# A change to a kernel

A Trainium2 kernel in raw Bass. Each change is traced through the code before it is run; then its result is given, and at the end why.

## The inputs

The reference program's inputs, by name, type and shape:

~~~text
L0_attn_hidden_states: float32 [8, 256, 256]
L0_attn_Wq: float32 [2048, 256]
L0_attn_Wk: float32 [8192, 256]
L0_attn_Wv: float32 [8192, 256]
L0_attn_conv_q: float32 [2048, 4]
L0_attn_conv_k: float32 [8192, 4]
L0_attn_conv_v: float32 [8192, 4]
L0_attn_Wf1: float32 [128, 256]
L0_attn_Wf2: float32 [2048, 128]
L0_attn_Wb: float32 [64, 256]
L0_attn_A_log: float32 [16]
L0_attn_dt_bias: float32 [2048]
L0_attn_Wg1: float32 [128, 256]
L0_attn_bg1: float32 [128]
L0_attn_Wg2: float32 [2048, 128]
L0_attn_bg2: float32 [2048]
L0_attn_onorm_w: float32 [128]
L0_attn_Wo: float32 [256, 2048]
L0_ffn_SU_ug: float32 [256]
L0_ffn_SU_dp: float32 [1024]
L0_ffn_Wscale_ug: float32 [2048]
L0_ffn_Wscale_dp: float32 [256]
L0_ffn_W_up: float32 [1024, 256]
L0_ffn_W_gate: float32 [1024, 256]
L0_ffn_W_down: float32 [256, 1024]
~~~

## The kernel

This version passes the check below. Parts that the changes do not touch are left out, as marked.

~~~python
from contextlib import ExitStack
import numpy as np
import concourse.bass as bass
from concourse import mybir
F32 = mybir.dt.float32
U32 = mybir.dt.uint32
ALU = mybir.AluOpType
ACT = mybir.ActivationFunctionType
P = 128
T = 256
D = 256
R = 4
# ... lines 13 to 18 stand in the diff
         (1, 30), (1, 31), (1, 32), (1, 33), (1, 34), (1, 35), (1, 36), (1, 37), (1, 1), (1, 2),
         (1, 4), (1, 5), (1, 7), (1, 8), (1, 10), (1, 11), (1, 13), (1, 14), (1, 16), (1, 17))
# ... lines 21 to 27 stand in the diff
    c = np.zeros((P, C_END), np.float32)
    r = np.arange(P)
    c[:, C_ID:C_ID + P] = np.eye(P)
    c[:, C_ONE:C_ONE + P] = 1.0
    had = np.array([[(-1.0) ** bin(i & j).count("1") for j in range(P)] for i in range(P)])
    c[:, C_HAD:C_HAD + P] = had
    c[:, C_RESET:C_RESET + 512] = (np.arange(512) % 32 != 0)[None]
    c[:, C_BD:C_BD + 32] = (r[:, None] // 32) == (np.arange(32)[None] // 8)
    ts, m = r % 8, (r % 32) // 8
    def mask(tokens, ok):
        out = np.zeros((P, 4, 5, len(tokens)), np.float32)
# ... lines 39 to 43 left out
    c[:, C_M0:C_M1] = mask((1, 3, 5, 7), lambda t, j: ts == t - 1)
    c[:, C_M1:C_M2] = mask((2, 3, 6, 7), lambda t, j: ts // 2 == t // 2 - 1)
    c[:, C_M2:C_SMALL] = mask((4, 5, 6, 7), lambda t, j: ts < 4)
    c[:, C_SMALL] = 1e-5
# ... lines 48 to 53 stand in the diff
    return c
class Stream:
    def __init__(self, e):
        self.e, self.stood = e, {}
    def wait_ge(self, sem, n):
        if n > self.stood.get(sem.name, 0):
            self.stood[sem.name] = n
            self.e.wait_ge(sem, n)
class Tiles:
    pass
def nth(s, per, j):
    return max(0, s * per + j + 1)
def every(s, per):
    return max(0, (s + 1) * per)
def build(nc, x, out, wkq, wv, wo, vec, wf1, wg1, wb, bg1, wu, wd, fvec, wsd, cst, B, H):
    NT = B * T // 512
    NS = NT * H
# ... lines 71 to 73 left out
    with ctx:
        def sem(name):
            return ctx.enter_context(nc.semaphore(name))
        def dram(name, shape):
            return nc.dram_tensor(name, shape, F32, kind="Internal").ap()
        x1_d = dram("x1_d", [TOK, D])
        x2_d = dram("x2_d", [TOK, D])
        xnT_d = dram("xnT_d", [NT, P, 2, 512])
        fg_d = dram("fg_d", [NT, P, 2, 512])
        beta_d = dram("beta_d", [TOK, H * R])
        wuh_d = dram("wuh_d", [P, 2, 2 * INTER])
        wdh_d = dram("wdh_d", [P, 8, D])
# ... lines 86 to 94 stand in the diff
        d_cst = sem("d_cst")
        s_phase = sem("s_phase")
        def by_tile(a):
            return a.rearrange("(n j p) d -> n p j d", j=4, p=P)
        def ffn_tiles(first):
# ... lines 100 to 102 left out
            def sb(name, shape):
                return tctx.enter_context(nc.sbuf_tensor(f"{name}{tag}", shape, F32))
# ... lines 105 to 114 left out
            f.xt = sb("xt", [P, 2, 4, D])
            f.xn = sb("xn", [P, 4, D])
            f.wuh = sb("wuh", [P, 2, 2 * INTER])
            f.wdh = sb("wdh", [P, 8, D])
            f.xT = sb("xT", [P, 2, 512])
            f.gs = sb("gs", [P, 2, 512])
            f.x1 = sb("x1", [P, 2, 4, D])
            f.hh = sb("hh", [P, 8, 512])
            if first:
                f.wut = sb("wut", [P, 2, 2 * INTER])
                f.wdt = sb("wdt", [P, 8, D])
                f.wsb = sb("wsb", [P, D])
# ... lines 127 to 135 left out
            f.d_wd, f.d_fv, f.d_low = (sem(f"d_{n}{tag}") for n in ("wd", "fv", "low"))
            f.d_wu, f.d_x, f.d_o, f.d_p = ([sem(f"d_{n}{tag}{i}") for i in range(2)] for n in ("wu", "x", "o", "p"))
            f.d_fold = sem(f"d_fold{tag}")
            f.s_s1, f.s_fly, f.s_mm, f.s_act, f.s_vec = (sem(f"s_{n}{tag}") for n in ("s1", "fly", "mm", "act", "vec"))
            f.s_ln, f.s_sd = ([sem(f"s_{n}{tag}{i}") for i in range(2)] for n in ("ln", "sd"))
# ... lines 141 to 170 left out
        def ffn_sync(e, f):
            w = Stream(e)
            r = Tiles()
            def load():
# ... lines 175 to 184 left out
                if NU:
                    w.wait_ge(a_k, every(NS - 1, 5))
# ... lines 187 to 193 left out
            def store(n):
# ... lines 195 to 197 left out
                e.dma_start(f.dst[n], f.x1[:, n % 2]).then_inc(f.d_o[n % 2], 16)
# ... lines 199 to 214 left out
        def ffn_sync_first(e, f, preload):
            w = Stream(e)
            r = ffn_sync(e, f)
            if f.first:
# ... lines 219 to 225 left out
                e.dma_start(cs[:, :], cst[:, 0:C_HAD]).then_inc(d_cst, 16)
# ... lines 227 to 244 left out
        def ffn_tensor(e, f):
            w = Stream(e)
            def mm(o, l, r, start, stop):
                return e.matmul(o, l, r, start=start, stop=stop, skip_group_check=True)
            def bank_for(*use):
                i = f.place[use]
                if f.prev[i] is not None:
                    w.wait_ge(*f.emptied[f.prev[i]])
                elif i < f.cut:
                    w.wait_ge(a_E, every(NS - 1, 8))
                    w.wait_ge(v_Pd, every(NS - 1, 16))
                return bank[f.at[i]]
# ... lines 257 to 267 left out
            def turn(what, n, count):
# ... lines 269 to 330 left out
        def ffn_scalar(e, f):
# ... lines 332 to 336 left out
            def deviation(n, count):
                w.wait_ge(d_cst, 16)
                w.wait_ge(f.s_ln[count], nth(n, 4, 1))
                e.activation(f.sd[:, 0:4], f.mv[:, :, 1], ACT.Sqrt, bias=eps_c).then_inc(f.s_sd[count], 1)
# ... lines 341 to 345 left out
            def fold_up(n):
                w.wait_ge(f.d_fv, 16)
                w.wait_ge(f.s_fly, 2 * n + 2)
                for a in range(2):
                    e.activation(f.wuh[:, a, 512 * n:512 * n + 512], full("wu", a, n)[:, :], ACT.Copy,
                                 scale=sug[:, a:a + 1]).then_inc(f.s_act, 1)
            def gate(n, k):
# ... lines 353 to 355 left out
                e.activation(f.gs[:, k % 2, :], full("gate", n, k)[:, :], ACT.Silu,
                             scale=f.s1[:, 8 + k:9 + k]).then_inc(f.s_act, 1)
            def low(n):
# ... lines 359 to 364 left out
                e.activation(f.fg[:, n % 2, 1, :], full("g", n, 0)[:, :], ACT.Identity,
                             bias=f.b1[:, 0:1]).then_inc(f.s_act, 1)
# ... lines 367 to 396 left out
        def ffn_vector(e, f):
# ... lines 398 to 402 left out
            def scales():
                w.wait_ge(f.d_fv, 16)
                e.scalar_tensor_tensor(out=f.s1[:, 0:8], in0=wsu, scalar=1.0 / 16, in1=sdp, op0=MUL, op1=MUL).then_inc(f.s_s1, 1)
                e.tensor_scalar(f.s1[:, 8:16], wsg, 1.0 / 16, None, MUL).then_inc(f.s_s1, 1)
            def fly_up(n):
                w.wait_ge(f.d_wu[n // 2], 32 if n < 2 else 16)
                c = slice(512 * n, 512 * n + 512)
                e.tensor_tensor(f.wut[:, 0, c], f.wuh[:, 0, c], f.wuh[:, 1, c], ADD).then_inc(f.s_fly, 1)
                e.tensor_tensor(f.wut[:, 1, c], f.wuh[:, 0, c], f.wuh[:, 1, c], SUB).then_inc(f.s_fly, 1)
            def fly_down(i, src, dst):
# ... lines 413 to 416 left out
                e.tensor_tensor(d4[:, :, 0], s4[:, :, 0], s4[:, :, 1], ADD).then_inc(f.s_fly, 1)
                e.tensor_tensor(d4[:, :, 1], s4[:, :, 0], s4[:, :, 1], SUB).then_inc(f.s_fly, 1)
            def fold_down():
                for a in range(8):
                    e.scalar_tensor_tensor(out=f.wdh[:, a, :], in0=full("wd", a, 0)[:, 0:D], scalar=1.0 / 64,
                                           in1=f.wsb[:, :], op0=MUL, op1=MUL).then_inc(f.s_vec, 1)
# ... lines 423 to 439 left out
            def up(n, k):
# ... lines 441 to 450 left out
                e.scalar_tensor_tensor(out=f.hh[:, k, :], in0=o[:, :], scalar=f.s1[:, k:k + 1],
                                       in1=f.gs[:, k % 2, :], op0=MUL, op1=MUL).then_inc(f.s_vec, 1)
            def down(n, j):
                if n >= 2:
                    w.wait_ge(f.d_o[n % 2], 16 * (n // 2))
                e.tensor_tensor(f.x1[:, n % 2, j, :], full("down", n, j)[:, 0:D], f.xt[:, n % 2, j, :],
                                ADD).then_inc(f.s_vec, 1)
# ... lines 458 to 506 left out
        def sb(name, shape):
            return tctx.enter_context(nc.sbuf_tensor(name, shape, F32))
# ... lines 509 to 513 left out
        rn = sb("rn", [P, 2, 512])
# ... lines 515 to 519 left out
        X = sb("X", [P, 4, 16, 5, 8])
        X0 = sb("X0", [P, 16, 60])
        KQ = sb("KQ", [P, 2, 64, 5, 8])
# ... lines 523 to 525 left out
        hon = sb("hon", [P, 1])
        sq = sb("sq", [P, 512])
        kdec = sb("kdec", [P, 4, P])
        Pd = sb("Pd", [P, 16, 5, 8])
        V = sb("V", [P, 2, 16, P])
        kexp = sb("kexp", [P, 2, 16, P])
        kdT = sb("kdT", [P, 2, 16, P])
        qn = sb("qn", [P, 2, 512])
        E = sb("E", [P, 2, 16, 3, 32])
# ... lines 535 to 540 left out
        kn = sb("kn", [P, R, 8])
# ... lines 542 to 544 left out
        sg = sb("sg", [P, 2, 512])
        egl = sb("egl", [P, 3, 16])
        Ztf = sb("Ztf", [P, 16, P])
        Zc = sb("Zc", [P, 16, 64])
        Ztc = sb("Ztc", [P, 16, 32])
        Ys = sb("Ys", [P, 8, 32])
        Rs = sb("Rs", [P, 2, P])
# ... lines 552 to 557 stand in the diff
        cw = vc[:, 0:H * 4 * NBLK]
        dtb = vc[:, H * 36:H * 37]
        bg2 = vc[:, H * 37:H * 38]
        alog = vc[:, H * 38:H * 39]
        onw = vc[:, H * 39:H * 39 + 1]
        x1 = sb("x1m", [P, 2, 4, D])
# ... lines 564 to 566 left out
        d_vc, d_fd, d_fe = (sem(f"d_{n}") for n in ("vc", "fd", "fe"))
        d_wk, d_wv, d_wo, d_xn = ([sem(f"d_{n}{i}") for i in range(2)] for n in ("wk", "wv", "wo", "xn"))
        d_lb, d_x1, d_x2 = ([sem(f"d_{n}{i}") for i in range(2)] for n in ("lb", "xr", "xs"))
        s_posa, s_zero = sem("s_posa"), sem("s_zero")
        p_k, p_v, p_gate, p_decay, p_norm = (sem(f"p_{n}") for n in ("k", "v", "gate", "decay", "norm"))
        p_turn, p_prod, p_vt = (sem(f"p_{n}") for n in ("turn", "prod", "vt"))
# ... lines 573 to 586 stand in the diff
            for p in range(-1, NS + 3):
                for what, j, back, s_emptied, per, place in order:
                    if 0 <= p - back < NS:
                        before[what, j, p - back] = k % count, latest[k % count]
                        latest[k % count] = s_emptied, nth(p - back, per, place)
                        k += 1
            return before
# ... lines 594 to 603 stand in the diff
        acc_use = turns([
            ("k", 2, 0, a_k, 5, 2), ("v", 0, 1, a_v, 4, 0), ("v", 1, 1, a_v, 4, 1),
            ("k", 3, 0, a_k, 5, 3), ("k", 4, 0, a_k, 5, 4), ("v", 2, 1, a_v, 4, 2),
            ("v", 3, 1, a_v, 4, 3), ("k", 0, -1, a_k, 5, 0), ("k", 1, -1, a_k, 5, 1),
# ... lines 608 to 610 left out
        def delta_sync(e, ffn):
# ... lines 612 to 620 left out
            def load_wo(s):
                w.wait_ge(p_out, every(s - 2, 2))
                e.dma_start(WO[:, s % 2, :], wo[s % H]).then_inc(d_wo[s % 2], 16)
# ... lines 624 to 640 left out
            def load_x1(n):
                w.wait_ge(d_x2[n % 2], 16 * (n // 2))
                e.dma_start(x1[:, n % 2], by_tile(x1_d)[n]).then_inc(d_x1[n % 2], 16)
# ... lines 644 to 664 left out
            for p in range(-1, NS + 3):
                s = p - 3
                if 0 <= s < NS:
# ... lines 668 to 670 left out
                    if h == H - 1:
                        w.wait_ge(v_out, every(s, 2))
                        e.dma_start(by_tile(x2_d)[n], x1[:, n % 2]).then_inc(d_x2[n % 2], 16)
# ... lines 674 to 701 left out
        def delta_tensor(e, ffn):
# ... lines 703 to 710 left out
            def mm(o, l, r, start=True, stop=True):
                return e.matmul(o, l, r, start=start, stop=stop, skip_group_check=True)
            def bank_for(what, j, s):
                i, emptied = bank_use[what, j, s]
                if emptied:
                    w.wait_ge(*emptied)
                return bank[i]
            def keys(xx):
                return xx[:, 0:R, :].rearrange("p i t -> p (i t)")
            def project_k(s, b):
# ... lines 721 to 725 left out
                o = bank_for("k", b, s)
                mm(o[:, :], WK[:, s % 2, b * P:(b + 1) * P], xnT[:, n % 2, 0, :], True, False)
                mm(o[:, :], WK[:, s % 2, (5 + b) * P:(6 + b) * P], xnT[:, n % 2, 1, :], False, True).then_inc(p_k, 1)
            def project_v(s, b):
# ... lines 730 to 734 left out
                o = bank_for("v", b, s)
                mm(o[:, :], WV[:, s % 2, b * P:(b + 1) * P], xnT[:, n % 2, 0, :], True, False)
                mm(o[:, :], WV[:, s % 2, (4 + b) * P:(5 + b) * P], xnT[:, n % 2, 1, :], False, True).then_inc(p_v, 1)
            def gate(s):
# ... lines 739 to 743 left out
                o = bank_for("gate", 0, s)
                mm(o[:, :], WV[:, s % 2, 8 * P:9 * P], fg[:, 1, :]).then_inc(p_gate, 1)
            def decay(s):
# ... lines 747 to 750 left out
                w.wait_ge(d_fd, 16 * (n + 1))
                o = bank_for("decay", 0, s)
                mm(o[:, :], WK[:, s % 2, 10 * P:11 * P], fg[:, 0, :]).then_inc(p_decay, 1)
# ... lines 754 to 762 stand in the diff
                o = bank_for("vturn", q, s)
                w.wait_ge(a_v, every(s, 4))
                for c in range(4):
                    ins = e.transpose(o[:, P * c:P * c + P], V[:, s % 2, 4 * q + c, :], ident)
                ins.then_inc(p_vt, 1)
            def turn(s, q):
                if not 0 <= s < NS:
                    return
                o = bank_for("turn", q, s)
# ... lines 772 to 775 left out
            def products(s, q, l):
                if not 0 <= s < NS:
                    return
                if l == 0:
                    w.wait_ge(v_Pd, nth(s, 16, 4 * q - 1))
                    w.wait_ge(a_E, nth(s, 8, 2 * q - 1))
                    w.wait_ge(g_X0, nth(s, 4, q))
                else:
                    w.wait_ge(v_X, nth(s, 16, 4 * q + l - 1))
                for ii in range(4):
                    gb = 4 * ii
                    o3 = bank[3][:, 120 * ii:120 * ii + 120].rearrange("p (g c) -> p g c", g=3)
                    for g in range(4):
                        o = bank[2][half(g), 100 * ii:100 * ii + 100]
                        xg = X[:, max(l - 1, 0), gb + g]
                        if l == 0:
                            ins = mm(o[:, 0:60], X0[:, gb + g, 0:32], X0[:, gb + g, :])
                        elif l == 1:
                            ins = mm(o[:, 60:80], keys(xg),
                                     xg.rearrange("p i (a c b) -> p (i a) c b", a=2, c=2)[:, :, 1, :])
                        elif l == 2:
                            ins = mm(o[:, 80:100], keys(xg), xg[:, :, 4:8])
                    for p in range(2):
                        if l == 3:
                            ins = mm(o3[64 * p:64 * p + 32, 2 * p, :], keys(X[:, 2, gb + 2 * p]),
                                     X[:, 2, gb + 2 * p + 1].rearrange("p i t -> p (i t)"))
# ... lines 802 to 805 left out
            def first(s, hb):
# ... lines 807 to 810 left out
                w.wait_ge(a_E, every(s, 8))
# ... lines 812 to 831 left out
            def third(s, hb):
# ... lines 833 to 835 left out
                for c in range(8):
                    u = 8 * hb + c
                    ins = mm(bank[4][64:128, 64 * c:64 * c + 64], E[0:64, s % 2, u, 1:3].rearrange("p g c -> p (g c)"),
                             Zc[0:64, u, :])
                ins.then_inc(p_inv[2], 1)
            def fourth(s, hb):
# ... lines 842 to 844 left out
                for c in range(8):
                    u = 8 * hb + c
                    ins = mm(bank[4][0:64, 64 * c:64 * c + 64], Y4[64:128, c, :], Ztf[64:128, u, 64:128])
                ins.then_inc(p_inv[3], 1)
            def rhs(s, hb, c):
# ... lines 850 to 855 left out
                else:
                    w.wait_ge(v_S, nth(s, 12, 2 * (c - 2) + hb))
                mm(bank[5 + hb][:, 0:P], kexp[:, s % 2, u, :], S[:, hb, c % 2, :]).then_inc(p_rhs, 1)
            def solve(s, hb, c):
# ... lines 860 to 864 left out
                else:
                    w.wait_ge(v_Rs, nth(s, 14, 2 * (c - 1) + hb))
                mm(bank[5 + hb][:, P:2 * P], Ztf[:, 8 * hb + c, :], Rs[:, hb, :]).then_inc(p_sol, 1)
            def update(s, hb, c):
                if not 0 <= s < NS:
                    return
                u = 8 * hb + c
                if c == 0:
# ... lines 873 to 879 stand in the diff
                o = bank[7][:, 32 * u:32 * u + 32]
                ins = mm(o, Us[:, hb, :], At[:, s % 2, u, :], True, c == 0)
                if c:
                    ins = mm(o, S[:, hb, c % 2, :], qn[:, s % 2, 32 * u:32 * u + 32], False, True)
                ins.then_inc(p_o, 1)
# ... lines 885 to 898 stand in the diff
                    ins = mm(b[:, D * j:D * j + D], o2[:, t0:t0 + P], WO[:, s % 2, :])
                ins.then_inc(p_out, 1)
            w.wait_ge(d_cst, 16)
            for p in range(-1, NS + 3):
# ... lines 903 to 907 left out
                turn(p - 2, 3)
# ... lines 909 to 1023 left out
        def delta_scalar(e, ffn):
# ... lines 1025 to 1032 left out
            def act(o, i, f, bias=0.0, scale=1.0):
                if f == ACT.Copy:
                    return e.activation(o, i, f, scale=scale)
                return e.activation(o, i, f, bias=bias, scale=scale)
# ... lines 1037 to 1041 left out
            def tap_k(s, b):
                if not 0 <= s < NS:
                    return
                w.wait_ge(p_k, nth(s, 5, b))
                c0 = ((s % H) * NBLK + b) * 4
                act(acc_for("k", b, s), bank[bank_use["k", b, s][0]][:, :], ACT.Copy,
                    scale=cw[:, c0 + 3:c0 + 4]).then_inc(a_tapk, 1)
            def tap_v(s, b):
# ... lines 1050 to 1053 left out
                act(acc_for("v", b, s), bank[bank_use["v", b, s][0]][:, :], ACT.Copy,
                    scale=cw[:, c0 + 3:c0 + 4]).then_inc(a_tapv, 1)
            def silu_k(s, b):
# ... lines 1057 to 1061 left out
                w.wait_ge(v_qn, every(s - 2, 1))
                w.wait_ge(v_ck, nth(s, 15, 3 * b + 2))
                av = acc[:, acc_use["k", b, s][0], :].rearrange("p (g t) -> p g t", t=8)
                act(KQ[:, s % 2, :, b, :], av, ACT.Silu).then_inc(a_k, 1)
            def silu_v(s, b):
                if not 0 <= s < NS:
                    return
                w.wait_ge(v_Rs, every(s - 2, 14))
                w.wait_ge(v_cv, nth(s, 12, 3 * b + 2))
                av = acc[:, acc_use["v", b, s][0], :].rearrange("p (g t) -> p g t", t=8)
                dst = V[:, s % 2].rearrange("p u (g i t) -> p (u g) i t", g=4, i=R)[:, :, b, :]
                act(dst, av, ACT.Silu).then_inc(a_v, 1)
            def gate_out(s):
                if not 0 <= s < NS:
# ... lines 1076 to 1082 stand in the diff
                if not 0 <= s < NS:
                    return
                h, r = s % H, rn[:, 0, :]
                if k == 0:
                    w.wait_ge(p_decay, every(s, 1))
                    w.wait_ge(a_F, every(s - 1, 12))
                    act(r, bank[bank_use["decay", 0, s][0]][:, :], ACT.Abs, bias=dtb[:, h:h + 1]).then_inc(a_decay, 1)
                if k == 1:
                    w.wait_ge(a_decay, nth(s, 3, 0))
                    act(r, r, ACT.Exp, scale=-1.0).then_inc(a_decay, 1)
                if k == 2:
                    w.wait_ge(a_decay, nth(s, 3, 1))
                    act(r, r, ACT.Ln, bias=one_c).then_inc(a_decay, 1)
            def above(s):
# ... lines 1097 to 1101 left out
                act(sp_t[:, :], bank[bank_use["decay", 0, s][0]][:, :], ACT.Relu, bias=dtb[:, h:h + 1]).then_inc(a_relu, 1)
            def square(s):
                if not 0 <= s < NS:
# ... lines 1105 to 1121 stand in the diff
                if k == 0:
                    w.wait_ge(v_n2, every(s, 1))
                    w.wait_ge(v_knT, every(s - 1, 1))
                    act(kn[:, :, :].rearrange("p i t -> p t i"), Cn[:, :, :], ACT.Ln, scale=float(2 ** LN_SHIFT)).then_inc(a_kn, 1)
                else:
                    w.wait_ge(a_kn, nth(s, 2, 0))
                    act(kn[:, :, :], kn[:, :, :], ACT.Exp, scale=0.5, bias=unshift_c).then_inc(a_kn, 1)
            def turned_v(s, q):
# ... lines 1130 to 1132 left out
                act(V[:, s % 2, 4 * q:4 * q + 4, :].rearrange("p n d -> p (n d)"),
                    bank[bank_use["vturn", q, s][0]][:, :], ACT.Copy).then_inc(a_vt, 1)
            def factors(s, l):
# ... lines 1136 to 1139 left out
                if l == 0:
                    w.wait_ge(v_C, every(s, 1))
                    w.wait_ge(g_kexp, every(s - 1, 4))
                    w.wait_ge(v_qn, every(s - 1, 1))
                    w.wait_ge(g_X0, every(s - 1, 4))
                    w.wait_ge(v_X, every(s - 1, 16))
                    act(Fe[:, 0, :], C[:, :], ACT.Exp, scale=nA).then_inc(a_F, 1)
                    w.wait_ge(v_S, every(s - 3, 12))
                    act(egl[:, s % 3, :], C[:, 31:512:32], ACT.Exp, scale=nA).then_inc(a_F, 1)
                    act(F0[:, :], sp_t[:, 1:512:2], ACT.Exp, scale=nA).then_inc(a_F, 1)
                    return
                d = rn[:, l % 2, :]
                w.wait_ge(v_d, nth(s, 5, l - 1))
                if l < 5:
                    dvw = d.rearrange("p (n a b) -> p n a b", a=2, b=1 << l)
                    fvw = Fl[:, l - 1, :].rearrange("p (n a b) -> p n a b", a=2, b=1 << l)
                    act(fvw[:, :, 0, :], dvw[:, :, 0, :], ACT.Exp, scale=pA).then_inc(a_F, 1)
                    act(fvw[:, :, 1, :], dvw[:, :, 1, :], ACT.Exp, scale=nA).then_inc(a_F, 1)
                else:
                    act(Fe[:, 1, :], d, ACT.Exp, scale=nA).then_inc(a_F, 1)
            def turned(s, q):
# ... lines 1161 to 1163 left out
                if q == 0:
                    w.wait_ge(p_o, every(s - 2, 16))
                act(kdT[:, s % 2, 4 * q:4 * q + 4, :].rearrange("p n d -> p (n d)"),
                    bank[bank_use["turn", q, s][0]][:, :], ACT.Copy).then_inc(a_kdT, 1)
            def keep(s, b):
                if not 0 <= s < NS:
                    return
                w.wait_ge(p_prod, nth(s, 20, 5 * b + 4))
                w.wait_ge(p_o, every(s - 2, 16))
                w.wait_ge(v_bd, every(s - 2, 1))
                n = slice(4 * b, 4 * b + 4)
                src = bank[3][:, 0:480].rearrange("p (n g c) -> p n g c", n=4, g=3)
                act(E[:, s % 2, n].rearrange("p n g c -> p (n g) c"), src[:, :, :, 0:32].rearrange("p n g c -> p (n g) c"),
                    ACT.Copy).then_inc(a_E, 1)
                act(At[:, s % 2, n, 8:32].rearrange("p n (g t) -> p n g t", g=3), src[:, :, :, 32:40], ACT.Copy).then_inc(a_E, 1)
            def place(s, g):
# ... lines 1180 to 1183 left out
                w.wait_ge(p_o, every(s - 1, 16))
                act(Ztf[q, :, q], Ztc[q, :, :], ACT.Copy).then_inc(a_Ztf, 1)
            def shift(s):
# ... lines 1187 to 1190 left out
                act(Zc[32:64, :, 32:64], Zc[32:64, :, 0:32], ACT.Copy).then_inc(a_Zc, 1)
            def first(s, hb):
# ... lines 1193 to 1195 left out
                act(Ys[:, :, :].rearrange("p n c -> p (n c)"), bank[4][:, 0:256], ACT.Copy).then_inc(a_Ys, 1)
            def second(s, hb):
# ... lines 1198 to 1203 left out
                act(Zc[32:64, n, 0:32], pv[32:64], ACT.Copy, scale=-1.0).then_inc(a_W, 1)
                act(Ztf[0:32, n, 32:64], pv[0:32], ACT.Copy, scale=-1.0).then_inc(a_W, 1)
                act(Ztf[64:96, n, 96:128], pv[64:96], ACT.Copy, scale=-1.0).then_inc(a_W, 1)
            def third(s, hb):
# ... lines 1208 to 1210 left out
                act(Y4[64:128, :, :].rearrange("p n c -> p (n c)"), bank[4][64:128, :], ACT.Copy).then_inc(a_Y4, 1)
            def fourth(s, hb):
# ... lines 1213 to 1215 left out
                act(Ztf[0:64, 8 * hb:8 * hb + 8, 64:128], bank[4][0:64, :].rearrange("p (n c) -> p n c", n=8),
                    ACT.Copy, scale=-1.0).then_inc(a_Z, 1)
            def rhs(s, hb, c):
# ... lines 1219 to 1221 left out
                w.wait_ge(a_vt, every(s, 4))
                w.wait_ge(v_knT, every(s, 1))
                w.wait_ge(p_sol, nth(s - 1, 16, 14 + hb))
                act(Rs[:, hb, :], V[:, s % 2, u, :], ACT.Copy, scale=knT[:, s % 2, u:u + 1]).then_inc(a_Rs, 1)
            def update(s, hb, c):
# ... lines 1227 to 1229 left out
                act(S[:, hb, 1, :], bank[5 + hb][:, 2 * P:3 * P], ACT.Copy, scale=-1.0).then_inc(a_S, 1)
            def solve(s, hb, c):
                if not 0 <= s < NS:
                    return
                w.wait_ge(p_sol, nth(s, 16, 2 * c + hb))
                act(Us[:, hb, :], bank[5 + hb][:, P:2 * P], ACT.Copy).then_inc(a_Us, 1)
            def out_square(s):
# ... lines 1237 to 1253 stand in the diff
            act(hbg[:, :], bg2, ACT.Copy, scale=0.5).then_inc(s_posa, 1)
            w.wait_ge(s_posa, 2)
            w.wait_ge(s_zero, 8)
            for p in range(-1, NS + 3):
# ... lines 1258 to 1264 left out
                tap_k(p, 2)
# ... lines 1266 to 1295 left out
                tap_k(p, 3)
                out_square(p - 3)
                e.preload_act_table_set("natural_log_exp_and_others")
# ... lines 1299 to 1311 stand in the diff
                place(p - 2, 0)
                place(p - 2, 1)
                place(p - 2, 2)
# ... lines 1315 to 1329 left out
                keep(p - 1, 2)
                spare(p - 2, 33)
                turned_v(p - 2, 3)
                silu_v(p - 1, 2)
                first(p - 2, 1)
# ... lines 1335 to 1345 stand in the diff
                tap_k(p + 1, 0)
                third(p - 2, 1)
                factors(p, 0)
# ... lines 1349 to 1351 left out
                keep(p - 1, 3)
# ... lines 1353 to 1359 left out
                tap_k(p + 1, 1)
# ... lines 1361 to 1366 left out
        def delta_vector(e, ffn):
# ... lines 1368 to 1375 left out
            def tt(o, a, b, op):
                return e.tensor_tensor(o, a, b, op)
            def stt(o, a, sc, b, op0, op1):
                return e.scalar_tensor_tensor(out=o, in0=a, scalar=sc, in1=b, op0=op0, op1=op1)
            def tap(s, b, j, i, m):
# ... lines 1381 to 1384 left out
                return stt(av[:, :, k:T], bv[:, :, 0:T - k], cw[:, c0 + m:c0 + m + 1], av[:, :, k:T], MUL, ADD)
            def conv_k(s, b, m):
# ... lines 1387 to 1390 left out
                else:
                    w.wait_ge(v_ck, nth(s, 15, 3 * b + 1 - m))
                tap(s, b, acc_use["k", b, s][0], bank_use["k", b, s][0], m).then_inc(v_ck, 1)
            def conv_v(s, b, m):
# ... lines 1395 to 1400 left out
                tap(s, 5 + b, acc_use["v", b, s][0], bank_use["v", b, s][0], m).then_inc(v_cv, 1)
            def softplus(s):
# ... lines 1403 to 1406 left out
                tt(sp_t[:, :], sp_t[:, :], rn[:, 0, :], ADD).then_inc(v_sp, 1)
            def add_up(s):
                if not 0 <= s < NS:
                    return
                w.wait_ge(v_sp, every(s, 1))
                w.wait_ge(a_F, every(s - 1, 12))
                e.tensor_tensor_scan(C[:, :], cs[:, C_RESET:C_RESET + 512], sp_t[:, :], 0.0, MUL, ADD).then_inc(v_C, 1)
            def clamp(s):
# ... lines 1415 to 1428 stand in the diff
                d = rn[:, l % 2, :]
# ... lines 1430 to 1436 stand in the diff
                if l < 5:
                    b = 1 << l
                    cv = C[:, :].rearrange("p (n b) -> p n b", b=2 * b)
                    tt(d.rearrange("p (n b) -> p n b", b=2 * b), cv,
                       cv[:, :, b - 1:b].broadcast_to([P, 256 // b, 2 * b]), SUB).then_inc(v_d, 1)
                else:
                    cv = C[:, :].rearrange("p (n t) -> p n t", t=32)
                    tt(d.rearrange("p (n t) -> p n t", t=32), cv[:, :, 31:32].broadcast_to([P, 16, 32]), cv,
                       SUB).then_inc(v_d, 1)
# ... lines 1446 to 1452 stand in the diff
                    Fe[:, 0, :].rearrange("p (g t) -> p g t", t=8), MUL, MUL).then_inc(v_qn, 1)
# ... lines 1454 to 1460 stand in the diff
                tt(X[:, l - 1], KQ[:, s % 2, 16 * q:16 * q + 16], f.unsqueeze(2).broadcast_to([P, 16, 5, 8]),
                   MUL).then_inc(v_X, 1)
            def evacuate(s, b, l):
# ... lines 1464 to 1467 left out
                pd = Pd[:, n]
                rows = pd.rearrange("p n i t -> p (n i) t")
                def put(o, m, cols, d, c):
                    mk = cs[:, m:m + cols].bitcast(U32).rearrange("p (n c) -> p n c", c=c)
                    return e.copy_predicated(o, mk, d.rearrange("p n (a c) -> p n a c", c=c))
                if l == 0:
                    w.wait_ge(p_prod, nth(s, 20, 5 * b + 4))
                    w.wait_ge(v_in, every(s - 1, 1))
                    w.wait_ge(v_bd, every(s - 1, 1))
                    e.copy_predicated(pd.rearrange("p n i t -> p n (i t)"),
                                      cs[:, C_MD:C_M0].bitcast(U32).rearrange("p (n c) -> p n c", n=4),
                                      src[:, :, 0:40]).then_inc(v_Pd, 1)
                else:
                    w.wait_ge(v_Pd, nth(s, 16, 4 * b + l - 1))
                if l == 1:
                    put(rows[:, :, 1:8:2], C_M0, 80, src[:, :, 40:60], 4).then_inc(v_Pd, 1)
                if l == 2:
                    put(pd.rearrange("p n i (a c b) -> p (n i a) c b", a=2, c=2)[:, :, 1, :], C_M1, 80,
                        src[:, :, 60:80], 2).then_inc(v_Pd, 1)
                if l == 3:
                    put(rows[:, :, 4:8], C_M2, 80, src[:, :, 80:100], 4).then_inc(v_Pd, 1)
            def diagonal(s):
                if not 0 <= s < NS:
                    return
                w.wait_ge(v_Pd, every(s, 16))
                w.wait_ge(a_E, every(s, 8))
                bd = cs[:, C_BD:C_BD + 32].bitcast(U32).rearrange("p (g t) -> p g t", g=4)
                e.copy_predicated(At[:, s % 2, :, :].rearrange("p n (g t) -> p n g t", g=4),
                                  bd.unsqueeze(1).broadcast_to([P, 16, 4, 8]),
                                  Pd[:, :, 4, :].unsqueeze(2).broadcast_to([P, 16, 4, 8])).then_inc(v_bd, 1)
            def take(s):
                if not 0 <= s < NS:
                    return
                w.wait_ge(v_Pd, every(s, 16))
# ... lines 1502 to 1505 left out
            def norm(s, k):
# ... lines 1507 to 1510 left out
                if k == 0:
# ... lines 1512 to 1514 left out
                    e.tensor_scalar(Cn[:, :, :], LD, 1e-24, None, MAX).then_inc(v_n2, 1)
                elif k == 1:
                    w.wait_ge(v_n2, every(s, 1))
                    w.wait_ge(a_kn, nth(s, 2, 0))
                    e.reciprocal(Cn[:, :, :], Cn[:, :, :]).then_inc(v_Cn, 1)
                else:
                    w.wait_ge(v_Cn, nth(s, 2, 0))
                    w.wait_ge(d_lb[n % 2], 128 * (n // 2 + 1))
                    tt(Cn[:, :, :], Cn[:, :, :], beta, MUL).then_inc(v_Cn, 1)
            def weigh(s):
# ... lines 1525 to 1528 left out
                tt(la, la, Cn[:, :, :].unsqueeze(3).broadcast_to([P, 8, R, 32]), MUL).then_inc(v_LA, 1)
            def lengths(s):
                if not 0 <= s < NS:
                    return
                w.wait_ge(a_kn, every(s, 2))
                w.wait_ge(v_Rs, every(s - 2, 14))
                e.transpose(knT[:, s % 2, :], kn[:, :, :].rearrange("p i t -> p (i t)")).then_inc(v_knT, 1)
# ... lines 1536 to 1545 left out
            def turn(s):
# ... lines 1547 to 1551 left out
            def rhs(s, hb, c):
# ... lines 1553 to 1557 left out
                stt(Rs[:, hb, :], V[:, s % 2, u, :], knT[:, s % 2, u:u + 1], bank[5 + hb][:, 0:P], MUL, ADD).then_inc(v_Rs, 1)
            def update(s, hb, c):
# ... lines 1560 to 1563 left out
                if c == 1:
                    w.wait_ge(a_F, nth(s, 12, 1))
                    w.wait_ge(a_S, nth(s, 2, hb))
                else:
                    w.wait_ge(v_S, nth(s, 12, 2 * (c - 2) + hb))
# ... lines 1569 to 1593 stand in the diff
            e.tensor_scalar(negA[:, :], posA[:, :], -1.0, None, MUL).then_inc(s_zero, 1)
            e.memset(Pd[:, :, :, :], 0.0).then_inc(s_zero, 1)
            e.tensor_scalar(hon[:, :], onw, 0.5 * SCALE, None, MUL).then_inc(s_zero, 1)
# ... lines 1597 to 1602 left out
            for p in range(-1, NS + 3):
# ... lines 1604 to 1657 left out
                conv_k(p, 3, 0)
                evacuate(p - 1, 0, 2)
                evacuate(p - 1, 0, 3)
# ... lines 1661 to 1672 stand in the diff
                output(p - 3, 1)
                evacuate(p - 1, 1, 3)
                unfold(p - 2, 0)
                unfold(p - 2, 1)
                turn(p - 2)
# ... lines 1678 to 1699 left out
                distance(p, 1)
                evacuate(p - 1, 3, 0)
                evacuate(p - 1, 3, 1)
# ... lines 1703 to 1709 stand in the diff
                norm(p - 1, 1)
                conv_k(p + 1, 0, 1)
                norm(p - 1, 2)
# ... lines 1713 to 1736 left out
        def delta_gpsimd(e):
            w = Stream(e)
            def spread(s, q, what):
                if not 0 <= s < NS:
                    return
                kq = KQ[:, s % 2]
                def scaled(o, f, hf):
                    f = f[:, P * q + 64 * hf:P * q + 64 * hf + 64].rearrange("p (g t) -> p g t", t=8)
                    g0 = 16 * q + 8 * hf
                    return e.tensor_tensor(o.rearrange("p u (g i t) -> p (u g) i t", g=4, i=R), kq[:, g0:g0 + 8, 0:R, :],
                                           f.unsqueeze(2).broadcast_to([P, 8, R, 8]), MUL)
                w.wait_ge(a_k, nth(s, 5, 3))
                w.wait_ge(a_F, every(s, 12))
# ... lines 1750 to 1754 left out
                else:
                    w.wait_ge(p_o, every(s - 2, 16))
# ... lines 1757 to 1759 left out
                    ins.then_inc(g_kexp, 1)
            def level(s, q):
                if not 0 <= s < NS:
# ... lines 1763 to 1769 stand in the diff
                e.tensor_tensor(X0[:, :, 40:60].rearrange("p g (i t) -> p g i t", t=4), kk[:, :, :, 1:8:2],
                                f.unsqueeze(2).broadcast_to([P, 16, 5, 4]), MUL).then_inc(g_X0, 1)
            def begin(s):
# ... lines 1773 to 1779 left out
                for k in range(2):
                    for hf in range(2):
                        a = 32 * hf + 17 * k
                        e.tensor_scalar(flat[:, a:a + 463:66], Cn[:, :, 2 * hf + k], half_c[hf], None,
                                        MUL).then_inc(g_init, 1)
            def rows(s, j0):
# ... lines 1786 to 1789 left out
                for j in range(j0, min(j0 + 4, 31)):
# ... lines 1791 to 1793 left out
                    e.tensor_tensor(tmp, LA[:, j + 1:32, 8 * (j % R) + j // R].unsqueeze(2).broadcast_to([P, rr, cc]),
                                    LZ[:, j, 0:cc].unsqueeze(1).broadcast_to([P, rr, cc]), MUL).then_inc(g_row, 1)
# ... lines 1796 to 1867 left out
def kernel(**a):
# ... lines 1869 to 1873 left out
    H = g["L0_attn_A_log"].shape[0]
    def halves(w):
        return w.T.reshape(2, P, -1).transpose(1, 0, 2)
    L = "L0_attn_"
# ... lines 1878 to 1886 left out
    wo = g[L + "Wo"].reshape(D, H, P).transpose(1, 2, 0)
# ... lines 1888 to 1912 left out
~~~

## The check

Each version is built for the chip and then run in the instruction-level simulator with its race detector on. The run must end, and the outputs must be finite and agree with the reference within bounds. A version can fail by a data race, a semaphore race, a deadlock, NaN or inf, wrong values, a read of memory that it has not written, or a refusal by the build. The simulator fills memory that was never written with NaN and refuses most reads of bytes that still belong to an earlier tile. The race detector takes semaphore waits and drains, with what follows from them, as order. Queue order serves between TensorE's matmuls and transposes, except in the row-tile case below; on another engine it does not order a compute instruction's write after an earlier compute instruction's read, whatever the distance. It also counts as data races, when nothing orders them, two engines on one PSUM bank and 32-partition quadrant, reads included; two matmuls from different row tiles of one tiling mode into one bank and quadrant; and two Pool instructions in which different Q7 cores both read or both write the same 16 partitions, the cores being counted from each operand's start partition. A wait on an engine's compute instruction covers its earlier compute instructions. Most reads of SBUF or PSUM bytes last written under another tensor's name are refused, padding included.

## Change 1, to the kernel above

~~~diff
--- before.py
+++ after.py
@@ -13,6 +13,7 @@
 INTER = 1024
 SCALE = 128.0 ** -0.5
 LN_SHIFT = 20
+RMS_SHIFT = 30
 NBLK = 9
 UNITS = 13
 DRAIN = ((2, 10), (2, 11), (2, 13), (2, 14), (2, 16), (2, 17), (2, 19), (2, 20), (2, 22), (2, 23),
@@ -21,7 +22,7 @@
 MUL, ADD, SUB, MAX = ALU.mult, ALU.add, ALU.subtract, ALU.max
 C_ID, C_ONE, C_RESET, C_BD, C_MD = 0, 128, 256, 768, 800
 C_M0, C_M1, C_M2, C_SMALL = 960, 1040, 1120, 1200
-C_SEL = C_SMALL + 4
+C_SEL = C_SMALL + 5
 C_HAD = C_SEL + 18
 C_END = C_HAD + P
 def constants():
@@ -48,6 +49,7 @@
     c[:, C_SMALL + 1] = 0.5 * LN_SHIFT * np.log(2.0)
     c[:, C_SMALL + 2] = 1.0
     c[:, C_SMALL + 3] = -0.5 * LN_SHIFT * np.log(2.0)
+    c[:, C_SMALL + 4] = 0.5 * RMS_SHIFT * np.log(2.0)
     c[:, C_SEL:C_SEL + 16] = (r[:, None] % 16) == np.arange(16)[None]
     for half in range(2):
         c[:, C_SEL + 16 + half] = r % 32 // 16 == half
@@ -86,9 +88,8 @@
         bank = [ctx.enter_context(nc.psum_tensor(f"bank{i}", [P, 512], F32)) for i in range(8)]
         cs = ctx.enter_context(nc.sbuf_tensor("cs", [P, C_HAD], F32))
         ident = cs[:, C_ID:C_ID + P]
-        ones = cs[:, C_ONE:C_ONE + P]
         eps_c = cs[:, C_SMALL:C_SMALL + 1]
-        shift_c = cs[:, C_SMALL + 1:C_SMALL + 2]
+        shift_c = cs[:, C_SMALL + 4:C_SMALL + 5]
         unshift_c = cs[:, C_SMALL + 3:C_SMALL + 4]
         one_c = cs[:, C_SMALL + 2:C_SMALL + 3]
         half_c = [cs[:, C_SEL + 16 + half:C_SEL + 17 + half] for half in range(2)]
@@ -552,6 +553,9 @@
         Us = sb("Us", [P, 2, P])
         S = sb("S", [P, 2, 2, P])
         o2 = sb("o2", [P, 512])
+        qlen = sb("qlen", [P, 4, 4])
+        rstd = sb("rstd", [P, 2, 4])
+        n2_at, ms_at = bank[5][:, 384:388], bank[6][:, 384:388]
         WO = sb("WO", [P, 2, D])
         LB = sb("LB", [P, 2, 8, H * R])
         vc = sb("vc", [P, H * 4 * NBLK + 3 * H + 1])
@@ -573,14 +577,14 @@
         p_inv = [sem(f"p_inv{i}") for i in range(4)]
         p_rhs, p_sol, p_upd, p_o, p_ms, p_out = (sem(f"p_{n}") for n in ("rhs", "sol", "upd", "o", "ms", "out"))
         a_tapk, a_tapv, a_k, a_v, a_gate, a_decay = (sem(f"a_{n}") for n in ("tapk", "tapv", "k", "v", "gate", "decay"))
-        a_sq, a_rn, a_F, a_kdT, a_E, a_vt, a_kn = (sem(f"a_{n}") for n in ("sq", "rn", "F", "kdT", "E", "vt", "kn"))
+        a_sq, a_wo, a_F, a_kdT, a_E, a_vt, a_kn = (sem(f"a_{n}") for n in ("sq", "wo", "F", "kdT", "E", "vt", "kn"))
         a_Ztf, a_Zc, a_Ys, a_W, a_Y4, a_Z = (sem(f"a_{n}") for n in ("Ztf", "Zc", "Ys", "W", "Y4", "Z"))
         a_Rs, a_Us, a_S, a_osq, a_ms, a_relu = (sem(f"a_{n}") for n in ("Rs", "Us", "S", "osq", "ms", "relu"))
         v_ck, v_cv, v_sp, v_C = (sem(f"v_{n}") for n in ("ck", "cv", "sp", "C"))
-        v_max, v_kq, v_d, v_qn, v_X, v_Pd, v_bd = (sem(f"v_{n}") for n in ("max", "kq", "d", "qn", "X", "Pd", "bd"))
+        v_max, v_d, v_qn, v_X, v_Pd, v_bd = (sem(f"v_{n}") for n in ("max", "d", "qn", "X", "Pd", "bd"))
         v_in, v_LA, v_Zc, v_Ztc = (sem(f"v_{n}") for n in ("in", "LA", "Zc", "Ztc"))
         v_n2, v_Cn, v_knT = (sem(f"v_{n}") for n in ("n2", "Cn", "knT"))
-        v_Rs, v_S, v_o, v_out = (sem(f"v_{n}") for n in ("Rs", "S", "o", "out"))
+        v_Rs, v_S, v_o, v_ms, v_out = (sem(f"v_{n}") for n in ("Rs", "S", "o", "ms", "out"))
         g_zero, g_kdec, g_kexp, g_copy, g_X0, g_init, g_row = (sem(f"g_{n}") for n in ("zero", "kdec", "kexp", "copy", "X0", "init", "row"))
         def turns(order, count):
             before, latest, k = {}, [None] * count, 0
@@ -594,10 +598,10 @@
         bank_use = turns([
             ("turn", 3, 2, a_kdT, 4, 3), ("k", 2, 0, v_ck, 15, 8), ("v", 0, 1, v_cv, 12, 2),
             ("decay", 0, 0, a_relu, 1, 0), ("v", 1, 1, v_cv, 12, 5), ("k", 3, 0, v_ck, 15, 11),
-            ("ms", 0, 3, a_ms, 3, 0), ("k", 4, 0, v_ck, 15, 14), ("out", 0, 3, v_out, 2, 0),
+            ("k", 4, 0, v_ck, 15, 14), ("out", 0, 3, v_out, 2, 0),
             ("out", 1, 3, v_out, 2, 1), ("gate", 0, 1, a_gate, 1, 0), ("vturn", 0, 2, a_vt, 4, 0),
             ("v", 2, 1, v_cv, 12, 8), ("v", 3, 1, v_cv, 12, 11), ("vturn", 1, 2, a_vt, 4, 1),
-            ("vturn", 2, 2, a_vt, 4, 2), ("turn", 0, 1, a_kdT, 4, 0), ("norm", 0, 0, v_max, 1, 0),
+            ("vturn", 2, 2, a_vt, 4, 2), ("turn", 0, 1, a_kdT, 4, 0),
             ("vturn", 3, 2, a_vt, 4, 3), ("turn", 1, 1, a_kdT, 4, 1), ("k", 0, -1, v_ck, 15, 2),
             ("k", 1, -1, v_ck, 15, 5), ("turn", 2, 1, a_kdT, 4, 2),
         ], 2)
@@ -754,9 +758,11 @@
             def total(s):
                 if not 0 <= s < NS:
                     return
-                o = bank_for("norm", 0, s)
                 w.wait_ge(a_sq, every(s, 1))
-                mm(o[:, :], ones, sq[:, :]).then_inc(p_norm, 1)
+                w.wait_ge(v_max, every(s - 1, 1))
+                for j in range(4):
+                    ins = mm(n2_at[:, j:j + 1], sq[:, P * j:P * j + P], one_c)
+                ins.then_inc(p_norm, 1)
             def turn_v(s, q):
                 if not 0 <= s < NS:
                     return
@@ -873,7 +879,8 @@
                     w.wait_ge(v_bd, every(s, 1))
                     w.wait_ge(a_kdT, every(s, 4))
                     w.wait_ge(v_qn, every(s, 1))
-                    w.wait_ge(v_o, every(s - 1, 2))
+                    w.wait_ge(v_o, every(s - 1, 1))
+                    w.wait_ge(a_osq, every(s - 1, 1))
                 w.wait_ge(a_Us, nth(s, 16, 2 * c + hb))
                 if c < 7:
                     mm(bank[5 + hb][:, 2 * P:3 * P], kdT[:, s % 2, u, :], Us[:, hb, :]).then_inc(p_upd, 1)
@@ -885,14 +892,16 @@
             def mean_square(s):
                 if not 0 <= s < NS:
                     return
-                o = bank_for("ms", 0, s)
                 w.wait_ge(a_osq, every(s, 1))
-                mm(o[:, :], ones, o2[:, :]).then_inc(p_ms, 1)
+                w.wait_ge(v_ms, every(s - 1, 1))
+                for j in range(4):
+                    ins = mm(ms_at[:, j:j + 1], sq[:, P * j:P * j + P], one_c)
+                ins.then_inc(p_ms, 1)
             def output(s, q):
                 if not 0 <= s < NS:
                     return
-                w.wait_ge(v_o, every(s, 2))
-                w.wait_ge(d_wo[s % 2], 16 * (s // 2 + 1))
+                w.wait_ge(v_o, every(s, 1))
+                w.wait_ge(a_wo, every(s, 1))
                 b = bank_for("out", q, s)
                 for j in range(2):
                     t0 = P * (2 * q + j)
@@ -1076,7 +1085,7 @@
                     return
                 h = s % H
                 w.wait_ge(p_gate, every(s, 1))
-                w.wait_ge(v_o, every(s - 2, 2))
+                w.wait_ge(v_o, every(s - 2, 1))
                 act(sg[:, s % 2, :], bank[bank_use["gate", 0, s][0]][:, :], ACT.Tanh, scale=0.5,
                     bias=hbg[:, h:h + 1]).then_inc(a_gate, 1)
             def decay(s, k):
@@ -1105,17 +1114,13 @@
                     return
                 w.wait_ge(a_k, every(s, 5))
                 w.wait_ge(p_norm, every(s - 1, 1))
+                w.wait_ge(p_ms, every(s - 3, 1))
                 act(sq[:, :].rearrange("p (g t) -> p g t", t=8), KQ[:, s % 2, :, 4, :], ACT.Square).then_inc(a_sq, 1)
-            def root(s, k):
-                if not 0 <= s < NS:
-                    return
-                r = rn[:, 0, :]
-                if k == 0:
-                    w.wait_ge(v_max, every(s, 1))
-                    act(r, r, ACT.Ln, scale=float(2 ** LN_SHIFT)).then_inc(a_rn, 1)
-                else:
-                    w.wait_ge(a_rn, nth(s, 2, 0))
-                    act(r, r, ACT.Exp, scale=-0.5, bias=shift_c).then_inc(a_rn, 1)
+            def fold(s):
+                if not 0 <= s < NS:
+                    return
+                w.wait_ge(d_wo[s % 2], 16 * (s // 2 + 1))
+                act(WO[:, s % 2, :], WO[:, s % 2, :], ACT.Copy, scale=hon[:, 0:1]).then_inc(a_wo, 1)
             def length(s, k):
                 if not 0 <= s < NS:
                     return
@@ -1237,17 +1242,19 @@
                 if not 0 <= s < NS:
                     return
                 w.wait_ge(p_o, every(s, 16))
-                w.wait_ge(p_out, every(s - 1, 2))
-                act(o2[:, :], bank[7][:, :], ACT.Square, scale=SCALE).then_inc(a_osq, 1)
+                w.wait_ge(p_ms, every(s - 1, 1))
+                w.wait_ge(p_norm, every(min(s + 2, NS - 1), 1))
+                act(sq[:, :], bank[7][:, :], ACT.Square).then_inc(a_osq, 1)
             def out_root(s, k):
                 if not 0 <= s < NS:
                     return
+                r = rstd[:, s % 2, :]
                 if k == 0:
-                    w.wait_ge(p_ms, every(s, 1))
-                    act(o2[:, :], bank[bank_use["ms", 0, s][0]][:, :], ACT.Ln, bias=eps_c, scale=1.0 / P).then_inc(a_ms, 1)
+                    w.wait_ge(v_ms, every(s, 1))
+                    act(r, r, ACT.Ln, scale=float(2 ** RMS_SHIFT)).then_inc(a_ms, 1)
                 else:
-                    w.wait_ge(a_ms, nth(s, 3, 0))
-                    act(o2[:, :], o2[:, :], ACT.Exp, scale=-0.5).then_inc(a_ms, 2)
+                    w.wait_ge(a_ms, nth(s, 2, 0))
+                    act(r, r, ACT.Exp, scale=-0.5, bias=shift_c).then_inc(a_ms, 1)
             w.wait_ge(d_cst, 16)
             w.wait_ge(d_vc, 16)
             act(posA[:, :], alog, ACT.Exp).then_inc(s_posa, 1)
@@ -1299,13 +1306,14 @@
                 decay(p, 2)
                 spare(p - 3, 22)
                 spare(p - 3, 23)
+                keep(p - 1, 0)
+                tap_k(p, 4)
                 out_root(p - 3, 0)
                 out_root(p - 3, 1)
-                keep(p - 1, 0)
-                tap_k(p, 4)
                 keep(p - 1, 1)
                 silu_k(p, 3)
                 silu_v(p - 1, 1)
+                fold(p - 3)
                 gate_out(p - 1)
                 turned_v(p - 2, 0)
                 shift(p - 2)
@@ -1335,11 +1343,9 @@
                 rhs(p - 2, 0, 0)
                 silu_v(p - 1, 3)
                 e.preload_act_table_set("natural_log_exp_and_others")
-                root(p, 0)
                 spare(p - 2, 34)
                 turned(p - 1, 1)
                 second(p - 2, 1)
-                root(p, 1)
                 spare(p - 2, 35)
                 solve(p - 2, 0, 0)
                 rhs(p - 2, 1, 0)
@@ -1415,14 +1421,8 @@
                 if not 0 <= s < NS:
                     return
                 w.wait_ge(p_norm, every(s, 1))
-                w.wait_ge(v_sp, every(s, 1))
-                e.tensor_scalar(rn[:, 0, :], bank[bank_use["norm", 0, s][0]][:, :], 1e-24, None, MAX).then_inc(v_max, 1)
-            def scale(s):
-                if not 0 <= s < NS:
-                    return
-                c = KQ[:, s % 2, :, 4, :]
-                w.wait_ge(a_rn, every(s, 2))
-                tt(c, c, rn[:, 0, :].rearrange("p (g t) -> p g t", t=8), MUL).then_inc(v_kq, 1)
+                w.wait_ge(v_ms, every(s - 4, 1))
+                e.tensor_scalar(qlen[:, s % 4, :], n2_at, 1e-24, 1e-5, MAX, MUL).then_inc(v_max, 1)
             def distance(s, l):
                 if not 0 <= s < NS:
                     return
@@ -1430,7 +1430,7 @@
                 if l == 1:
                     w.wait_ge(a_F, every(s - 1, 12))
                 elif l == 2:
-                    w.wait_ge(v_kq, every(s, 1))
+                    w.wait_ge(v_sp, every(s, 1))
                 else:
                     w.wait_ge(a_F, nth(s, 12, 3 + 2 * (l - 3) + 1))
                 w.wait_ge(v_C, every(s, 1))
@@ -1446,7 +1446,7 @@
             def query(s):
                 if not 0 <= s < NS:
                     return
-                w.wait_ge(v_kq, every(s, 1))
+                w.wait_ge(a_k, every(s, 5))
                 w.wait_ge(a_F, nth(s, 12, 0))
                 w.wait_ge(p_o, every(s - 2, 16))
                 stt(qn[:, s % 2, :].rearrange("p (g t) -> p g t", t=8), KQ[:, s % 2, :, 4, :], -1.0,
@@ -1454,7 +1454,7 @@
             def levels(s, q, l):
                 if not 0 <= s < NS:
                     return
-                w.wait_ge(v_kq, every(s, 1))
+                w.wait_ge(a_k, every(s, 5))
                 w.wait_ge(a_F, nth(s, 12, 2 + 2 * l))
                 w.wait_ge(p_prod, nth(s, 20, 5 * (q - 1) + l))
                 f = Fl[:, l - 1, 128 * q:128 * q + 128].rearrange("p (g t) -> p g t", t=8)
@@ -1569,25 +1569,33 @@
                 w.wait_ge(p_o, nth(s, 16, 2 * (c - 1) + hb))
                 stt(S[:, hb, (c + 1) % 2, :], S[:, hb, c % 2, :], egl[:, s % 3, u:u + 1], bank[5 + hb][:, 2 * P:3 * P],
                     MUL, SUB).then_inc(v_S, 1)
-            def gated(s, k):
-                if not 0 <= s < NS:
-                    return
-                if k == 0:
-                    w.wait_ge(a_ms, every(s, 3))
-                    w.wait_ge(a_gate, every(s, 1))
-                    stt(o2[:, :], sg[:, s % 2, :], 1.0, o2[:, :], ADD, MUL).then_inc(v_o, 1)
-                else:
-                    w.wait_ge(v_o, nth(s, 2, 0))
-                    stt(o2[:, :], bank[7][:, :], hon[:, 0:1], o2[:, :], MUL, MUL).then_inc(v_o, 1)
+            def gated(s):
+                if not 0 <= s < NS:
+                    return
+                w.wait_ge(p_o, every(s, 16))
+                w.wait_ge(a_gate, every(s, 1))
+                w.wait_ge(p_out, every(s - 1, 2))
+                stt(o2[:, :], sg[:, s % 2, :], 1.0, bank[7][:, :], ADD, MUL).then_inc(v_o, 1)
+            def deviation(s):
+                if not 0 <= s < NS:
+                    return
+                w.wait_ge(p_ms, every(s, 1))
+                w.wait_ge(v_max, every(s, 1))
+                w.wait_ge(v_out, every(s - 2, 2))
+                stt(rstd[:, s % 2, :], ms_at, SCALE * SCALE / P, qlen[:, s % 4, :], MUL, ADD).then_inc(v_ms, 1)
             def output(s, q):
                 if not 0 <= s < NS:
                     return
                 h, n = s % H, s // H
                 w.wait_ge(d_x1[n % 2], 16 * (n // 2 + 1))
+                w.wait_ge(a_ms, every(s, 2))
                 w.wait_ge(p_out, nth(s, 2, q))
                 w.wait_ge(v_out, nth(s - 1, 2, q))
-                xv = x1[:, n % 2, 2 * q:2 * q + 2, :].rearrange("p j d -> p (j d)")
-                tt(xv, bank[bank_use["out", q, s][0]][:, :], xv, ADD).then_inc(v_out, 1)
+                for j in range(2 * q, 2 * q + 2):
+                    xv = x1[:, n % 2, j, :]
+                    ins = stt(xv, bank[bank_use["out", q, s][0]][:, D * (j % 2):D * (j % 2) + D], rstd[:, s % 2, j:j + 1], xv,
+                              MUL, ADD)
+                ins.then_inc(v_out, 1)
             w.wait_ge(d_cst, 16)
             w.wait_ge(d_vc, 16)
             w.wait_ge(s_posa, 2)
@@ -1661,12 +1669,12 @@
                 query(p - 1)
                 spare(p - 3, 22)
                 spare(p - 3, 23)
-                gated(p - 3, 0)
-                gated(p - 3, 1)
+                gated(p - 3)
                 conv_k(p, 4, 2)
                 conv_k(p, 4, 1)
                 conv_k(p, 4, 0)
                 evacuate(p - 1, 1, 0)
+                deviation(p - 3)
                 output(p - 3, 0)
                 evacuate(p - 1, 1, 1)
                 evacuate(p - 1, 1, 2)
@@ -1703,7 +1711,6 @@
                 evacuate(p - 1, 3, 2)
                 evacuate(p - 1, 3, 3)
                 take(p - 1)
-                scale(p)
                 norm(p - 1, 0)
                 distance(p, 2)
                 conv_k(p + 1, 0, 2)
@@ -1763,7 +1770,7 @@
                     return
                 kk = KQ[:, s % 2, 16 * q:16 * q + 16]
                 f = F0[:, 64 * q:64 * q + 64].rearrange("p (g t) -> p g t", t=4)
-                w.wait_ge(v_kq, every(s, 1))
+                w.wait_ge(a_k, every(s, 5))
                 w.wait_ge(a_F, nth(s, 12, 2))
                 w.wait_ge(p_prod, nth(s, 20, 5 * (q - 1)))
                 e.tensor_copy(X0[:, :, 0:40], kk.rearrange("p g i t -> p g (i t)")).then_inc(g_copy, 1)
~~~

### Trace

1. The diff, hunk by hunk.
- Constants: `RMS_SHIFT = 30`, `C_SEL` moves by one, column `C_SMALL + 4` is new, `shift_c` points at it, `ones` goes.
- New SBUF `qlen` [P,4,4] and `rstd` [P,2,4]; new PSUM views `n2_at = bank[5][:, 384:388]`, `ms_at = bank[6][:, 384:388]`.
- Semaphores: `a_rn` and `v_kq` go; `a_wo` and `v_ms` come.
- `bank_use` loses "ms" and "norm".
- TensorE `total` and `mean_square`: four matmuls each, `sq` stationary, `one_c` moving. `update` waits on `v_o` (1 per s) and `a_osq`. `output` waits on `a_wo`.
- ScalarE: `gate_out` recounted; `square` waits on `p_ms`; `root` becomes `fold` on `WO`; `out_square` writes `sq`; `out_root` works on `rstd`; schedule changed.
- VectorE: `clamp` writes `qlen`; `scale` goes; `distance`, `query`, `levels` lose `v_kq`; `gated` is one instruction; `deviation` is new; `output` scales per j.
- GpSimd `level` waits on `a_k`.

2. Constants and operands. `C_SMALL + 4` is 1204 and `C_SEL` is 1205, so the new column is free. The load `cs[:, :] <- cst[:, 0:C_HAD]` carries it, under `d_cst`. Each new matmul has lhsT [128,128], rhs [128,1] and an fp32 output [128,1] with `start=True`. Columns 384:388 lie past the 0:384 that `rhs`, `solve` and `update` use. Those three are single matmuls with `start=True`, so the cleared bits harm no open group. `deviation` and `gated` each take one PSUM input.

3. Rotation. `turns` assigns banks 0 and 1 and records the previous user for each. Both removed entries take their emptiers (`a_ms`, `v_max`) with them, and `bank_for` waits on the recomputed user. Banks 5, 6 and 7 are outside this table and rest on hand-written waits alone.

4. Counts. `v_o` rises once per s, and all three waiters use `every(., 1)`. `a_ms` rises twice per s: `nth(s, 2, 0)` is 2s+1 and `every(s, 2)` is 2s+2. `v_out` still rises once per q, on the last `stt`, and a wait on it covers the earlier one. For s = 0, `every(-1, 1)` is 0 and `Stream` emits nothing.

5. Bank 7: who reads it, and in what order?
Before the change the chain was `out_square` (ScalarE reads `bank[7]`, `a_osq`), `mean_square` (`p_ms`), `out_root` (`a_ms`), `gated(s, 0)` waiting `a_ms` at `every(s, 3)`, then `gated(s, 1)` reading `bank[7]`. The VectorE read therefore followed the ScalarE read.
After the change the two reads are:
- ScalarE: `act(sq[:, :], bank[7][:, :], ACT.Square).then_inc(a_osq, 1)`, after `p_o >= every(s, 16)`, `p_ms`, `p_norm`.
- VectorE: `stt(o2[:, :], sg[:, s % 2, :], 1.0, bank[7][:, :], ADD, MUL)`, after `p_o >= every(s, 16)`, `a_gate >= every(s, 1)`, `p_out >= every(s - 1, 2)`.
Both cover all four quadrants. The Trainium skill, "PSUM — Partial Sum Buffer", states that a ScalarE read and a VectorE read of one bank and quadrant collide, at the same or at disjoint columns. The check counts that pair as a race.

6. Do the printed waits of `gated` order it after `out_square`? Take s = 0, p = 3.
- `p_o >= 16` releases both readers alike.
- `a_gate >= 1` is met by `gate_out(p - 1)` at p = 1, two trips before `out_square(0)`.
- `p_out >= 0` emits no wait.
For s = 1, p = 4: `a_gate >= 2` comes from p = 2, and `p_out >= 2` from `output(0, 1)`, a trip earlier. The last s has the same offsets. None of the three reaches `a_osq` of the same s. In the other direction, `out_square` waits on nothing of `v_o`, and ScalarE's only `v_o` wait, in `gate_out(p - 1)`, stands after `out_square(p - 3)` in the trip.

7. Does an earlier wait on the VectorE stream close it? The printed order at trip p is `conv_k(p, 3, 0)`, `evacuate(p - 1, 0, 2)`, `evacuate(p - 1, 0, 3)`, `query(p - 1)`, two `spare` calls, `gated(p - 3)`. On ScalarE it is `tap_k(p, 3)`, `out_square(p - 3)`, `decay(p, 2)`, then `keep(p - 1, 0)`, `tap_k(p, 4)`.
- `conv_k(p, 3, .)` uses the result of `tap_k(p, 3)`, which stands before `out_square`.
- `evacuate` with l = 2, 3 prints only `v_Pd` waits.
- `query(2)` waits `a_k >= 15`, `a_F >= nth(2, 12, 0) = 25`, `p_o >= 16`. Both ScalarE counts were reached at p = 2.
- `conv_k(p, 4, .)`, whose `tap_k(p, 4)` follows `out_square`, comes after `gated`.
- `softplus(p)` reads `rn[:, 0]` from `decay(p, 2)`, which follows `out_square`. Its waits and its place on the VectorE schedule are left out, as is the body of `spare`.
In the final trips, p = NS to NS + 2, `softplus(p)`, `conv_k(p, ..)` and `tap_k(p, ..)` are out of range, while `out_square(p - 3)` and `gated(p - 3)` still run for s = NS - 3 to NS - 1. At p = NS + 2 every function with argument p, p - 1 or p - 2 returns at once. There the two reads of bank 7 follow only `p_o`, with no printed edge between them.

8. Writer side of bank 7. `update(s, hb, 0)` now waits `v_o >= s` and `a_osq >= s`, so both readers of s - 1 finish before TensorE writes. This pair of waits treats the readers as independent, in line with step 6.

9. Banks 5 and 6. `total(s)` waits `a_sq` and `v_max` of s - 1, which guard `sq` and the earlier read of `n2_at`. `mean_square(s)` waits `a_osq` and `v_ms` of s - 1. Neither names `a_Us`, `a_S`, `v_Rs` or `v_S`, the readers of the same banks at columns 0:384. `clamp(p)` reads bank 5 in the part of the trip where `rhs(p - 2, 0, 0)` and `solve(p - 2, 0, 0)` appear. The TensorE schedule that decides these overlaps is left out, so a second bank conflict is possible but unproven.

10. Shared `sq`. `out_square(s)` at p = s + 3 waits `p_norm >= s + 3`, from `total(s + 2)` a trip earlier, clamped to NS at the end. `square(s)` waits `p_ms >= s - 2`, from `mean_square(s - 3)` of the same trip. Both writes thus follow the TensorE reads.

11. `qlen`, `rstd`, `WO`, `o2`. `clamp(s)` writes slot s % 4 after `v_ms` of s - 4, and `deviation` reads it after `v_max`. `rstd` is written by `deviation` after `v_out` of s - 2, then read under `v_ms` and `a_ms`. `fold` follows `d_wo`, and `load_wo` waits `p_out` of s - 2, which follows `a_wo`. `gated` overwrites `o2` after `p_out` of s - 1.

12. Removed `scale`. Its wait on `a_rn` ordered `distance(s, 2)`, which writes `rn[:, 0]`. The new `v_sp` wait covers the read by `softplus`, which is now the last use of that slot. Values: SCALE²/P · Σo² + 1e-5 · |q|² matches normalising q first, `hon` carries 0.5 · SCALE, and exp(-0.5 · ln(r · 2^30) + 15 · ln 2) is r^-0.5.

13. Weighing. Operands, counts and values hold. The change removes the `a_ms` wait that placed the VectorE read of bank 7 after the ScalarE read, and no printed line replaces it. The detector judges by waits, so the unordered pair counts on any schedule, from s = 0 or at the latest in the drain trips. The possible conflicts on banks 5 and 6 rank below it and are of the same kind. The forecast is a data race on PSUM bank 7 between `out_square` and `gated`.

Verdict before the run: it fails with a data race (chance of passing: 6 in 100).

### Result

The version failed with a data race.

~~~text
PsumBankConflict: PSUM bank conflict (core 0): DVE READ(bank7) and the earlier Activation READ(bank7) both use PSUM bank 7, partitions 0-31, and nothing orders them: the earlier instruction is Activation instruction #272 and engine DVE is only synchronized with Activation instructions through #271.
Prior Instruction I-42315 : ACT Activation wait:S[p_norm]>=3 out=[dt.float32@sq_set:[[512, 128], [1, 512]]] in=[dt.float32@bank7_set:[[512, 128], [1, 512]], 0, 1, 0] func=ActivationFunctionType.Square  update:S[a_osq]++1
Current Instruction I-55338 : DVE TensorScalarPtr wait:S[a_gate]>=1 out=[dt.float32@o2_set:[[512, 128], [1, 512]]] in=[dt.float32@sg_set:[[1024, 128], [1, 512]], 1, dt.float32@bank7_set:[[512, 128], [1, 512]]] op0=AluOpType.add reverse0=False op1=AluOpType.mult reverse1=False apply_transpose=False is_tensor_scalar_addr=False is_scalar_tensor_tensor=True is_tensor_tensor_scan=False negate_second_output=False  update:S[v_o]++1
~~~

## Trying a fix

Steps 5 to 7 found this fault. The message pairs Activation #272, the Square of `out_square(0)` with `p_norm` at 3, with the DVE read in `gated(0)`, which knows Activation only through #271. A repair can supply `a_osq` of the same s before `gated` reads `bank[7]`.

~~~diff
--- before.py
+++ after.py
@@ -1576,4 +1576,5 @@
                 w.wait_ge(a_gate, every(s, 1))
                 w.wait_ge(p_out, every(s - 1, 2))
+                w.wait_ge(a_osq, every(s, 1))
                 stt(o2[:, :], sg[:, s % 2, :], 1.0, bank[7][:, :], ADD, MUL).then_inc(v_o, 1)
             def deviation(s):
~~~

`a_osq` rises once per s, so `every(s, 1)` names exactly the Square that shares bank 7. `out_square` waits on nothing that `gated` of the same s produces, so no printed cycle arises. The run had reached trip 3, so one meeting of `total(2)` and `clamp(2)` with bank 5 likely went by clean. What remains is `deviation` on bank 6, the left-out TensorE order around `fold`, and later value checks. A pass is more likely than not. Chance of passing: 76 in 100.

The patched version passed the check.

The run confirms the added `a_osq` wait and ends step 9's suspicion of banks 5 and 6 for this check; the patched version was not run on a chip. The patch cures the fault. It fixes the order of the two bank 7 reads, the Square first, so that they can no longer overlap. The kept `p_o` wait in `gated` is now redundant, since the Square itself waits for `p_o` at `every(s, 16)`. The forecast's remark on bank 5 rested on left-out schedule lines and said likely.

## Why change 1 failed

Two engines on one PSUM bank and quadrant collide, read against read included: the rule stands in the check and in the Trainium skill, "PSUM — Partial Sum Buffer". In the passing kernel the chain `a_osq`, `p_ms`, `a_ms` kept the two reads apart. The skill states that the chip raises `PSUM_COLLISION` and colliding readers mostly get wrong data, so a chip is harmed whenever the reads overlap (not run).

The trace in hindsight. Steps 5 and 6 decided it.

The first result settles step 7's doubt for s = 0: there the left-out `softplus` and `spare` lines add no order that covers the Square, and the race appears at s = 0. Step 7's claim that every function returns at once at p = NS + 2 rested partly on left-out bodies.

Step 9's placing of `clamp(p)` rested on a left-out schedule line. Its suspected conflict on banks 5 and 6 did not appear: the patched version keeps `n2_at` and `ms_at` there and passed.

To carry over. When a change shortens a chain so that two engines each read one PSUM bank straight after the producer's semaphore, check that one reader is still ordered after the other, by a wait of its own or through a chain of waits, wherever they share a 32-partition quadrant: reads of one bank and quadrant collide too.
